# Attention products stage: ten-slot score ring sharing space with the residual buffer, value matmuls split in four pieces, and deeper lookahead of the transposed score matmuls

A Trainium2 kernel in raw Bass, reviewed for correctness before it was run.

## The reference

~~~python
import numpy as np
import jax
import jax.numpy as jnp
def _softmax(x, axis=-1):
    return jax.nn.softmax(x, axis=axis)
def _gelu(x):
    return jax.nn.gelu(x, approximate=True)
def _silu(x):
    return jax.nn.silu(x)
def _sigmoid(x):
    return jax.nn.sigmoid(x)
def _layernorm(x, axis=-1, eps=1e-5):
    m = jnp.mean(x, axis=axis, keepdims=True)
    v = jnp.var(x, axis=axis, keepdims=True)
    return (x - m) / jnp.sqrt(v + eps)
def _scatter_add(tgt, idx, src, axis=0):
    return tgt.at[idx].add(src)
def _segment_sum(src, seg, n):
    return jax.ops.segment_sum(src, seg, n)
kernel_name = 'mk_metaformer_d1_conv_nhwc384_1a5eb8'
def setup_inputs(seed: int = 0):
    np.random.seed(seed)
    _w = jnp.asarray
    def _rec_inputs():
        import jax
        import jax.numpy as jnp
        _gk = jax.random.key(seed)
        x = -0.0005963 + 1.001 * jax.random.normal(jax.random.fold_in(_gk, 1), (8, 32, 32, 384), jnp.float32)
        return x
    x = _rec_inputs()
    def _L0_conv_setup():
        import jax, jax.numpy as jnp
        import numpy as np
        B, H, W, DIM = (8, 32, 32, 384)
        HEAD_DIM = 32
        NUM_HEADS = DIM // HEAD_DIM
        ATTN_DIM = NUM_HEADS * HEAD_DIM
        GP_NUM = 20
        key = jax.random.key(seed)
        k1, k2, k3, k4 = jax.random.split(key, 4)
        x = jax.random.normal(k1, (B, H, W, DIM), dtype=jnp.float32)
        W_qkv = jax.random.normal(k2, (DIM, 3 * ATTN_DIM), dtype=jnp.float32) * DIM ** (-0.5)
        gp_w = jax.random.normal(k3, (GP_NUM, DIM), dtype=jnp.float32) * DIM ** (-0.5)
        t_param = jnp.ones((1,), dtype=jnp.float32)
        W_proj = jax.random.normal(k4, (ATTN_DIM, DIM), dtype=jnp.float32) * ATTN_DIM ** (-0.5)
        return {'x': x, 'W_qkv': W_qkv, 'gp_w': gp_w, 't_param': t_param, 'W_proj': W_proj}
    _L0_conv_all = _L0_conv_setup()
    _L0_conv_in = {k: v for k, v in _L0_conv_all.items() if k in ('W_qkv', 'gp_w', 't_param', 'W_proj', )}
    del _L0_conv_all
    def _L0_ffn_setup():
        import jax, jax.numpy as jnp
        import numpy as np
        D_MODEL = 384
        D_FF = 1536
        key = jax.random.key(seed)
        k_x, k1, k2, k3, k4 = jax.random.split(key, 5)
        std = 0.02
        return {'x': jax.random.normal(k_x, (16, 2048, D_MODEL), dtype=jnp.float32), 'c_fc_1': std * jax.random.normal(k1, (1536, 32), dtype=jnp.float32), 'c_fc_2': std * jax.random.normal(k2, (1, 12), dtype=jnp.float32), 'c_proj_1': std * jax.random.normal(k3, (32, 1536), dtype=jnp.float32), 'c_proj_2': std * jax.random.normal(k4, (12, 1), dtype=jnp.float32)}
    _L0_ffn_all = _L0_ffn_setup()
    _L0_ffn_in = {k: v for k, v in _L0_ffn_all.items() if k in ('c_fc_1', 'c_fc_2', 'c_proj_1', 'c_proj_2', )}
    del _L0_ffn_all
    return {
        "x": x,
        "L0_conv_W_qkv": _L0_conv_in["W_qkv"],
        "L0_conv_gp_w": _L0_conv_in["gp_w"],
        "L0_conv_t_param": _L0_conv_in["t_param"],
        "L0_conv_W_proj": _L0_conv_in["W_proj"],
        "L0_ffn_c_fc_1": _L0_ffn_in["c_fc_1"],
        "L0_ffn_c_fc_2": _L0_ffn_in["c_fc_2"],
        "L0_ffn_c_proj_1": _L0_ffn_in["c_proj_1"],
        "L0_ffn_c_proj_2": _L0_ffn_in["c_proj_2"],
    }
def reference(x, L0_conv_W_qkv, L0_conv_gp_w, L0_conv_t_param, L0_conv_W_proj, L0_ffn_c_fc_1, L0_ffn_c_fc_2, L0_ffn_c_proj_1, L0_ffn_c_proj_2):
    import jax
    import jax.numpy as jnp
    def _L0_conv_ref(x, W_qkv, gp_w, t_param, W_proj):
        import jax, jax.numpy as jnp
        import numpy as np
        B, H, W, DIM = (8, 32, 32, 384)
        HEAD_DIM = 32
        NUM_HEADS = DIM // HEAD_DIM
        ATTN_DIM = NUM_HEADS * HEAD_DIM
        GP_NUM = 20
        b, h, w, c = x.shape
        n = h * w
        scale = HEAD_DIM ** (-0.5)
        qkv = x.reshape(b, n, c) @ W_qkv
        q, k, v = jnp.split(qkv, 3, axis=-1)
        q = q.reshape(b, n, NUM_HEADS, HEAD_DIM).transpose(0, 2, 1, 3)
        k = k.reshape(b, n, NUM_HEADS, HEAD_DIM).transpose(0, 2, 1, 3)
        v = v.reshape(b, n, NUM_HEADS, HEAD_DIM).transpose(0, 2, 1, 3)
        attn = jax.nn.softmax(jnp.einsum('bhnd,bhmd->bhnm', q, k) * scale, axis=-1)
        gp = gp_w.reshape(NUM_HEADS, GP_NUM, HEAD_DIM)
        t = jax.nn.softplus(t_param)[0]
        gw = jax.nn.softmax(jnp.einsum('bhnd,hmd->bhnm', q, gp) / t, axis=-1)
        group_weight = jnp.einsum('bhnm,bhkm->bhnk', gw, gw)
        attn = attn * group_weight
        attn = attn / (attn.sum(axis=2, keepdims=True) + 1e-08)
        out = jnp.einsum('bhnm,bhmd->bhnd', attn, v)
        out = out.transpose(0, 2, 1, 3).reshape(b, h, w, ATTN_DIM)
        return out @ W_proj
    def _L0_ffn_ref(x, c_fc_1, c_fc_2, c_proj_1, c_proj_2):
        import jax, jax.numpy as jnp
        import numpy as np
        D_MODEL = 384
        D_FF = 1536
        w_fc = jnp.kron(c_fc_1, c_fc_2)
        w_proj = jnp.kron(c_proj_1, c_proj_2)
        h = x @ w_fc.T
        h = jax.nn.gelu(h, approximate=False)
        out = h @ w_proj.T
        return out
    def _gn(v, G=32, eps=1e-5):
        B_, H_, W_, C_ = v.shape
        g = v.reshape(B_, H_, W_, G, C_ // G)
        m = jnp.mean(g, axis=(1, 2, 4), keepdims=True)
        s = jnp.var(g, axis=(1, 2, 4), keepdims=True)
        return ((g - m) / jnp.sqrt(s + eps)).reshape(v.shape)
    def _ln_c(v, eps=1e-6):
        m = jnp.mean(v, axis=-1, keepdims=True)
        s = jnp.var(v, axis=-1, keepdims=True)
        return (v - m) / jnp.sqrt(s + eps)
    def _ln_t(v, eps=1e-5):
        m = jnp.mean(v, axis=-1, keepdims=True)
        s = jnp.var(v, axis=-1, keepdims=True)
        return (v - m) / jnp.sqrt(s + eps)
    def _to_tokens(v):
        B_, H_, W_, C_ = v.shape
        return v.reshape(B_, H_ * W_, C_)
    def _from_tokens(t, like):
        return t.reshape(like.shape)
    x = x + _L0_conv_ref(_ln_c(x), L0_conv_W_qkv, L0_conv_gp_w, L0_conv_t_param, L0_conv_W_proj)
    t = _to_tokens(x)
    t = t + _L0_ffn_ref(_ln_t(t), L0_ffn_c_fc_1, L0_ffn_c_fc_2, L0_ffn_c_proj_1, L0_ffn_c_proj_2)
    x = _from_tokens(t, x)
    return x
_drawn_inputs = setup_inputs
def setup_inputs(seed=0):
    import zlib
    import numpy as np
    out = dict(_drawn_inputs(seed))
    spreads = {}
    factors = {'L0_conv_gp_w': 8.0,
     'L0_ffn_c_fc_1': 8.0,
     'L0_ffn_c_fc_2': 8.0,
     'L0_ffn_c_proj_1': 8.0,
     'L0_ffn_c_proj_2': 8.0}
    for name, (base, spread) in spreads.items():
        noise = np.random.default_rng([zlib.crc32(name.encode()), seed]).standard_normal(out[name].shape)
        drawn = base * np.exp(spread * noise) if base else spread * noise
        out[name] = jnp.asarray(drawn.astype(out[name].dtype))
    for name, factor in factors.items():
        out[name] = (out[name] * factor).astype(out[name].dtype)
    return out
~~~

## The kernel before

This version passed the check below.

Parts that the change does not touch are left out, as marked.

~~~python
from contextlib import ExitStack
import concourse.bass as bass
from concourse import mybir
F32 = mybir.dt.float32
F32R = mybir.dt.float32r
ALU = mybir.AluOpType
ACT = mybir.ActivationFunctionType
X = mybir.AxisListType.X
P = 128
BATCH, TOK, DIM = 8, 1024, 384
HEAD_DIM, GP_NUM, FF = 32, 20, 1536
HEADS = DIM // HEAD_DIM
HG = P // HEAD_DIM
GROUPS = HEADS // HG
KC = DIM // P
TT = TOK // P
CH = 512
NC = TOK // CH
KRON = 32
KIN = DIM // KRON
FB = FF // P
NT = HG * TT
SCALE = float(HEAD_DIM) ** -0.5
SPLIT = 3 * HEAD_DIM
AUG = SPLIT + 2
def metaformer_layer(nc, x, w_qkv, w_proj, gp_blocks, t_param, fc1, fc2, p1, p2, out):
    x_t = x.rearrange("b (t p) c -> b t p c", p=P)
    out_t = out.rearrange("b (t p) c -> b t p c", p=P)
    with ExitStack() as ctx:
        def sb(name, shape, dt=F32):
            return ctx.enter_context(nc.sbuf_tensor(name, shape, dt))
        def sem(name):
            return ctx.enter_context(nc.semaphore(name))
        wqkv = sb("wqkv", [P, KC, 3 * DIM])
        wproj = sb("wproj", [P, KC, DIM])
        gpb = sb("gpb", [P, GROUPS, HG * GP_NUM])
        fc1_s = sb("fc1_s", [P, FF], F32R)
        fc2_row = sb("fc2_row", [P, DIM])
        p1_s = sb("p1_s", [P, FB, KRON])
        p2_s = sb("p2_s", [P, DIM])
        ident = sb("ident", [P, P])
        tpar = sb("tpar", [P, 8])
        x_in = sb("x_in", [P, 4, DIM])
        xn_t = sb("xn_t", [P, KC, TOK])
        attn_t = sb("attn_t", [P, GROUPS, TOK])
        y = sb("y", [P, 4, DIM])
        z = sb("z", [P, 4, KRON])
        z_s = sb("z_s", [P, CH], F32R)
        x_stats_s = sb("x_stats_s", [P, TT, 8])
        x_var = sb("x_var", [P, TT])
        x_rstd = sb("x_rstd", [P, TT])
        y_stats_s = sb("y_stats_s", [P, 4, 8])
        y_var = sb("y_var", [P, 4])
        y_rstd = sb("y_rstd", [P, 4])
        minus_half = sb("minus_half", [P, 4])
        eps1 = sb("eps1", [P, 1])
        eps2 = sb("eps2", [P, 4])
        src = sb("src", [P, TOK])
        hi = [sb(f"{n}_hi", [P, TOK], F32R) for n in ("q", "k", "g")]
        lo = [sb(f"{n}_lo", [P, TOK], F32R) for n in ("q", "k", "g")]
        gw = sb("gw", [P, NT, HEAD_DIM])
        gmax = sb("gmax", [P, NT])
        gsum = sb("gsum", [P, NT])
        grec = sb("grec", [P, NT])
        v_s = sb("v_s", [P, TOK])
        q_st = sb("q_st", [AUG, HG, TOK], F32R)
        k_st = sb("k_st", [AUG, HG, TOK], F32R)
        ga_st = sb("ga_st", [SPLIT, HG, TOK], F32R)
        gb_st = sb("gb_st", [SPLIT, HG, TOK], F32R)
        neg_max = sb("neg_max", [P, NT])
        row_sum = sb("row_sum", [P, NT])
        log_sum = sb("log_sum", [P, NT])
        neg_lse = sb("neg_lse", [P, NT])
        lse_hi = sb("lse_hi", [TT, P], F32R)
        lse_lo = sb("lse_lo", [TT, P], F32R)
        attn = sb("attn", [P, 2 * HG, TOK])
        csum = sb("csum", [P, 2, HG])
        crec = sb("crec", [P, 2, HG])
        vc = sb("vc", [P, 2, HG, HEAD_DIM])
        fc1_raw = attn[:, 4:6, :].rearrange("p a n -> p (a n)")[:, 0:FF]
        x_late = attn[:, 0:4, 0:DIM]
        k_src = attn[:, 2 * HG - 1, :]
        yn = attn[:, 0:4, CH:CH + DIM]
        mlp_part = attn[:, 6, CH:2 * CH]
        ps = ctx.enter_context(nc.psum_tensor("ps", [P, 8, CH], F32))
        def wide(slot):
            return ps[:, 2 * slot:2 * slot + 2, :].rearrange("p a n -> p (a n)")
        weights_in, t_in, ident_ok, const_ok = sem("weights_in"), sem("t_in"), sem("ident_ok"), sem("const_ok")
        t_neg, t_exp, t_act, t_dve, fc1_ok = sem("t_neg"), sem("t_exp"), sem("t_act"), sem("t_dve"), sem("fc1_ok")
        x_loaded = [sem("x_loaded0"), sem("x_loaded1")]
        x_stat, x_var_ok, x_rstd_ok, xn_ok = sem("x_stat"), sem("x_var_ok"), sem("x_rstd_ok"), sem("xn_ok")
        side_mm = [sem("side_mm0"), sem("side_mm1")]
        side_free = [sem("side_free0"), sem("side_free1")]
        split_hi, q_split, k_split, g_split = sem("split_hi"), sem("q_split"), sem("k_split"), sem("g_split")
        stacked = [sem(f"stacked{h}") for h in range(HG)]
# ... lines 96 to 98 left out
        lse_in = [sem(f"lse_in{h}") for h in range(HG)]
        st_mm, st_exp, gg_mm, a_ok, c_ok, vc_ok = sem("st_mm"), sem("st_exp"), sem("gg_mm"), sem("a_ok"), sem("c_ok"), sem("vc_ok")
        av_mm, av_ev = sem("av_mm"), sem("av_ev")
        y_in = [sem("y_loaded0"), sem("y_loaded1")]
        pj_mm, y_ok, y_stat, y_var_ok, y_rstd_ok, z_ok = sem("pj_mm"), sem("y_ok"), sem("y_stat"), sem("y_var_ok"), sem("y_rstd_ok"), sem("z_ok")
        z_tp, zh_ok, zl_ok = sem("z_tp"), sem("zh_ok"), sem("zl_ok")
        h_mm, h_ok, p_mm, p_ev, e_mm, out_ok = sem("h_mm"), sem("h_ok"), sem("p_mm"), sem("p_ev"), sem("e_mm"), sem("out_ok")
        stored = [sem("stored0"), sem("stored1")]
        dve_step, pool_step = sem("dve_step"), sem("pool_step")
        passed = {"sp": sem("sp_passed"), "pool": sem("pool_passed"), "dve": sem("dve_passed")}
        def stand_alone(engine, name):
            engine.sem_inc(passed[name], 1)
        def side_work(g, more):
            if g < GROUPS - 1:
                return [(0, "g", 0, 1), (1, "g", 1, 1), (2, "v", 0, 4), (6, "v", 1, 4), (10, "q", 0, 3),
# ... lines 114 to 123 left out
        FIRST = [(0, "x", t, 1) for t in range(TT)] + [(0, w, i, 1) for w in ("q", "logit", "k") for i in range(2)]
        PER_BATCH = [len(side_work(g, True)) for g in range(GROUPS)]
        BEFORE = [sum(PER_BATCH[:g]) for g in range(GROUPS)]
        def side_count(b, g, n):
            if b is None:
                return n // 2
            return len(FIRST) // 2 + b * (sum(PER_BATCH) // 2) + (BEFORE[g] + n) // 2
        def side_bank(b, g, n):
            return n % 2 if b is None else (BEFORE[g] + n) % 2
        def wait_side(engine, signal, b, g, more, what, part):
            work = FIRST if b is None else side_work(g, more)
            n = [w[1:3] for w in work].index((what, part))
            engine.wait_ge(signal[side_bank(b, g, n)], side_count(b, g, n) + 1)
        def run(engine, side, scores, products, post):
            for n, (_, what, part, _) in enumerate(FIRST):
# ... lines 139 to 154 left out
        def _(sp):
# ... lines 156 to 163 left out
            def load_x(b, c):
                sp.dma_start((x_in, x_late)[c][:, :, :], halves(x_t, b, c)).then_inc(x_loaded[c], 16)
            def load_y(b, c):
                sp.wait_ge(stored[c], 16 * b + 1)
                stand_alone(sp, "sp")
                sp.dma_start((y, x_in)[c][:, :, :], halves(x_t, b, c)).then_inc(y_in[c], 16)
# ... lines 170 to 180 left out
            def restack_qk(u, h):
                if h == 0:
                    sp.wait_ge(k_split, u + 1)
                    stand_alone(sp, "sp")
                sp.wait_ge(st_mm, u * NT * NC - NC * (HG - 1 - h) + 1)
                stand_alone(sp, "sp")
                stack_qk(h)
            def g_stacks_free(u):
                sp.wait_ge(g_split, u + 1)
                stand_alone(sp, "sp")
                sp.wait_ge(gg_mm, u * NT + 1)
                stand_alone(sp, "sp")
            def load_lse(b, g, more, h):
                wait_side(sp, side_free, b, g, more, "lse", h)
                stand_alone(sp, "sp")
                for r, part in enumerate((lse_hi, lse_lo)):
                    sp.dma_start(q_st[SPLIT + r:SPLIT + r + 1, h, :].bitcast(F32).rearrange("o (t n) -> o t n", n=P),
                                 part[:, :].bitcast(F32)).then_inc(lse_in[h], 16)
            for c in range(NC):
                load_x(0, c)
            sp.wait_ge(k_split, 1)
            for h in range(HG):
                stack_qk(h)
            def scores(b, g, more):
                u = b * GROUPS + g
                if g > 0:
                    restack_qk(u, 0)
                    if g == GROUPS - 1 and more:
                        sp.wait_ge(av_mm, (u * TT - 1) * NC)
                        stand_alone(sp, "sp")
                        load_x(b + 1, 1)
                    for h in range(1, HG):
                        restack_qk(u, h)
                g_stacks_free(u)
                stack_g(0)
                load_lse(b, g, more, 0)
                stack_g(1)
                stack_g(2)
                load_lse(b, g, more, 1)
                stack_g(3)
                load_lse(b, g, more, 2)
                if g == GROUPS - 2 and more:
                    sp.wait_ge(stored[1], 16 * b + 1)
                    stand_alone(sp, "sp")
                    load_x(b + 1, 0)
                if g == GROUPS - 1:
                    load_y(b, 0)
                    if more:
                        wait_side(sp, side_mm, b, g, more, "x", 3)
                        stand_alone(sp, "sp")
                    load_y(b, 1)
                load_lse(b, g, more, 3)
            def post(b, more):
                if more:
                    for h in range(HG):
                        restack_qk(b * GROUPS + GROUPS, h)
                for c in range(NC):
                    sp.wait_ge(out_ok, b * TT + 4 * c + 5)
                    stand_alone(sp, "sp")
                    sp.dma_start(halves(out_t, b, c), (y, x_in)[c][:, :, :]).then_inc(stored[c], 16)
            run(sp, lambda *a: None, scores, lambda *a: None, post)
            for c in range(NC):
                sp.wait_ge(stored[c], 16 * BATCH + 1)
        @block.gpsimd
        def _(pool):
            pool.memset(ident[:, :], 0.0).then_inc(pool_step, 1)
            pool.sem_inc(vc_ok, 1)
            pool.memset(minus_half[:, :], -0.5).then_inc(pool_step, 1)
            pool.memset(eps1[:, :], 1e-6).then_inc(pool_step, 1)
# ... lines 250 to 272 left out
            def prepare(b, g, more, u):
                for part in range(2):
                    wait_side(pool, side_free, b, g, more, "q", part)
                if b is not None:
                    for h in range(HG):
# ... lines 278 to 282 left out
                for part in range(2):
                    wait_side(pool, side_free, b, g, more, "k", part)
                split(1, k_src, u, 1, k_split)
            for t in range(TT):
                x_inverse_std(0, t)
            prepare(None, 0, True, 0)
            def scores(b, g, more):
                u = b * GROUPS + g
                for part in range(2):
                    wait_side(pool, side_free, b, g, more, "g", part)
                split(2, src, u, 2, g_split)
                if g == GROUPS - 1 and more:
                    for t in range(4, TT):
                        x_inverse_std(b + 1, t)
                if more or g < GROUPS - 1:
                    prepare(b, g, more, u + 1)
            def products(b, g, more):
                u = b * GROUPS + g
                for part in range(2):
                    wait_side(pool, side_free, b, g, more, "v", part)
                for m in range(TT):
                    pool.wait_ge(c_ok, u * TT + m + 1)
                    if m >= 2:
                        pool.wait_ge(av_mm, (u * TT + m - 1) * NC)
                    pool.tensor_tensor(vc[:, m % 2, :, :],
                                       v_s[:, m * P:(m + 1) * P].rearrange("p (h d) -> p h d", h=HG),
                                       crec[:, m % 2, :].unsqueeze(2).broadcast_to([P, HG, HEAD_DIM]),
                                       ALU.mult).then_inc(vc_ok, 1)
                    if g == GROUPS - 2 and more and 1 <= m <= 4:
                        x_inverse_std(b + 1, m - 1)
            def post(b, more):
                for c in range(NC):
                    n = b * NC + c
                    pool.wait_ge(y_stat, 4 * n + 4)
                    pool.tensor_tensor(y_var[:, :], y_stats_s[:, :, 7], eps2[:, :], ALU.add).then_inc(y_var_ok, 1)
                    pool.wait_ge(y_var_ok, n + 1)
                    pool.tensor_tensor(y_rstd[:, :], y_var[:, :], minus_half[:, :], ALU.pow).then_inc(y_rstd_ok, 1)
            run(pool, lambda *a: None, scores, products, post)
        @block.scalar
        def _(act):
# ... lines 323 to 328 left out
            def side(b, g, more, n, what, part, u):
                bank = side_bank(b, g, n)
                psb = ps[:, 6 + bank, :]
                half = slice(part * CH, (part + 1) * CH)
                if what == "logit":
                    if part == 1:
                        for w in range(2):
                            wait_side(act, side_free, b, g, more, "logit", w)
                        if b is None:
                            act.wait_ge(t_dve, 4)
                        act.activation(gw[:, :, 0:GP_NUM], gw[:, :, 0:GP_NUM], ACT.Exp,
                                       scale=tpar[:, 6:7]).then_inc(g_exp, 1)
                    return
                if what == "lse":
                    return
                act.wait_ge(side_mm[bank], side_count(b, g, n) + 1)
                if what == "x":
                    act.copy(xn_t[:, :, part * P:(part + 1) * P],
                             psb[:, 0:DIM].rearrange("p (k n) -> p k n", k=KC)).then_inc(side_free[bank], 1)
                elif what == "q":
                    if part == 0 and b is not None:
                        act.wait_ge(g_split, u)
                    act.mul(src[:, half], psb, SCALE).then_inc(side_free[bank], 1)
                elif what == "k":
                    act.copy(k_src[:, half], psb).then_inc(side_free[bank], 1)
                elif what == "v":
                    act.copy(v_s[:, half], psb).then_inc(side_free[bank], 1)
                elif what == "g":
                    if part == 0:
                        act.wait_ge(q_split, u)
                    act.copy(src[:, half], psb).then_inc(side_free[bank], 1)
            def take_output(b, g):
                act.wait_ge(av_mm, (b * GROUPS + g + 1) * TT * NC)
                act.copy(attn_t[:, g, :], wide(3)).then_inc(av_ev, 1)
            def scores(b, g, more):
                u = b * GROUPS + g
                for i in range(NT):
                    act.wait_ge(s_max, u * NT + i + 1)
                    act.activation(wide(i % 3), wide(i % 3), ACT.Exp, bias=neg_max[:, i:i + 1],
                                   accum_out=row_sum[:, i:i + 1]).then_inc(s_exp, 1)
                    if i == 0 and g > 0:
                        take_output(b, g - 1)
                    if i % TT == TT - 1:
                        h = i // TT
                        act.wait_ge(s_exp, u * NT + i + 1)
                        act.activation(log_sum[:, TT * h:TT * (h + 1)], row_sum[:, TT * h:TT * (h + 1)],
                                       ACT.Ln).then_inc(s_log, 1)
                    between(lambda what: 1 if what == "logit" else -1, i, side, b, g, more, u)
            def products(b, g, more):
                u = b * GROUPS + g
                for i in range(NT):
                    for c in range(NC):
                        act.wait_ge(st_mm, (u * NT + i) * NC + c + 2)
                        if i >= 2 * HG and i % HG == 0 and c == 0:
                            act.wait_ge(av_mm, (u * TT + i // HG - 1) * NC)
                        if i == 2 * HG - 1 and c == 0 and (more or g < GROUPS - 1):
                            act.wait_ge(k_split, u + 2)
                        act.activation(attn[:, i % (2 * HG), c * CH:(c + 1) * CH], ps[:, c, :],
                                       ACT.Exp).then_inc(st_exp, 1)
            def post(b, more):
                take_output(b, GROUPS - 1)
                act.preload_act_table(ACT.Gelu)
                for c in range(NC):
                    bc = b * NC + c
                    act.wait_ge(z_tp, bc + 1)
                    act.copy(z_s[0:KRON, :], ps[0:KRON, 0, :]).then_inc(zh_ok, 1)
                    act.copy(z_s[2 * KRON:3 * KRON, :], ps[0:KRON, 0, :]).then_inc(zh_ok, 1)
                    for f in range(FB):
                        act.wait_ge(h_mm, bc * FB + f + 1)
                        if f >= 2 * HG:
                            act.wait_ge(p_mm, bc * KC + f // 4 - 1)
                        act.activation(attn[:, f % (2 * HG), 0:CH], ps[:, 1 + f % 2, :], ACT.Gelu).then_inc(h_ok, 1)
                    act.wait_ge(p_mm, (bc + 1) * KC)
                    act.copy(mlp_part[:, :], ps[:, 3, :]).then_inc(p_ev, 1)
                act.preload_act_table_set("natural_log_exp_and_others")
            run(act, side, scores, products, post)
        @block.tensor
        def _(pe):
# ... lines 407 to 412 left out
            def side(b, g, more, n, what, part, u, step, steps):
                bank = side_bank(b, g, n)
                psb = ps[:, 6 + bank, :]
                if step == 0 and not (b is None and n < 2):
                    pe.wait_ge(side_free[bank], side_count(b, g, n))
                gn = 0 if b is None else (g + 1) % GROUPS
                if what == "x":
                    pe.wait_ge(xn_ok, (part + 1) if b is None else (b + 1) * TT + part + 1)
                    tile = (x_in, x_late)[part // 4][:, part % 4, :]
                    for k in range(KC):
                        mm = pe.transpose(psb[:, k * P:(k + 1) * P], tile[:, k * P:(k + 1) * P], ident[:, :])
                elif what in ("q", "k"):
                    if what == "q" and part == 0 and gn == 0 and step == 0:
                        for t in (TT - 2, TT - 1):
                            wait_side(pe, side_free, b, g, more, "x", t)
                    col = (what == "k") * DIM + gn * P
                    for k in range(KC * step // steps, KC * (step + 1) // steps):
                        mm = pe.matmul(psb, wqkv[:, k, col:col + P], xn_t[:, k, part * CH:(part + 1) * CH],
                                       start=(k == 0), stop=(k == KC - 1))
                elif what == "v":
                    for i in range(4 * step // steps, 4 * (step + 1) // steps):
                        t = 4 * part + i
                        for k in range(KC):
                            mm = pe.matmul(psb[:, i * P:(i + 1) * P], xn_t[:, k, t * P:(t + 1) * P],
                                           wqkv[:, k, 2 * DIM + g * P:2 * DIM + (g + 1) * P],
                                           start=(k == 0), stop=(k == KC - 1))
                elif what == "logit":
                    w = HG * GP_NUM
                    if part == 0:
                        for half in range(2):
                            wait_side(pe, side_free, b, g, more, "q", half)
                    for i in range(4):
                        t = 4 * part + i
                        mm = pe.matmul(psb[:, i * w:(i + 1) * w], src[:, t * P:(t + 1) * P], gpb[:, gn, :],
                                       start=True, stop=True)
                elif what == "g":
                    if part == 0:
                        pe.wait_ge(g_ok, u)
                    for i in range(4):
                        t = 4 * part + i
                        mm = pe.transpose(psb[:, i * P:(i + 1) * P],
                                          gw[:, HG * t:HG * (t + 1), :].rearrange("p h m -> p (h m)"), ident[:, :])
                elif what == "lse":
                    pe.wait_ge(lse_ok, (u - 1) * HG + part + 1)
                    mm = pe.transpose(psb[0:TT, 0:P], neg_lse[:, TT * part:TT * (part + 1)], ident[:, :])
                if step == steps - 1:
                    mm.then_inc(side_mm[bank], 1)
            def side_steps(b, g, more, i, u):
                for n, (at, what, part, length) in enumerate(side_work(g, more)):
                    if at <= i < at + length:
                        side(b, g, more, n, what, part, u + 1, i - at, length)
            def weigh_values(b, g, m, c):
                pe.wait_ge(vc_ok, (b * GROUPS + g) * TT + m + 2)
                for h in range(HG):
                    mm = pe.matmul(ps[HEAD_DIM * h:HEAD_DIM * (h + 1), 6 + c, :], vc[:, m % 2, h, :],
                                   attn[:, HG * (m % 2) + h, c * CH:(c + 1) * CH],
                                   start=(m == 0), stop=(m == TT - 1))
                mm.then_inc(av_mm, 1)
            def scores(b, g, more):
                u = b * GROUPS + g
                for i in range(NT):
                    h, t = i // TT, i % TT
                    if t == 0:
                        pe.wait_ge(stacked[h], (u + 1) * 6 * 16)
                    if i >= 3:
                        pe.wait_ge(s_exp, u * NT + i - 2)
                    elif g > 0 and i == 0:
                        pe.wait_ge(st_exp, u * NT * NC)
                    elif g > 0:
                        pe.wait_ge(a_ok, u * NT + i - 2)
                    for c in range(NC):
                        mm = pe.matmul(ps[:, 2 * (i % 3) + c, :], q_st[0:SPLIT, h, t * P:(t + 1) * P],
                                       k_st[0:SPLIT, h, c * CH:(c + 1) * CH], start=True, stop=True)
                    mm.then_inc(s_mm, 1)
                    if i == 1:
                        if g > 0:
                            for c in range(NC):
                                weigh_values(b, g - 1, TT - 1, c)
                            pe.wait_ge(av_ev, u + 1)
                        else:
                            pe.wait_ge(out_ok, b * TT + 1)
                        side_steps(b, g, more, 0, u)
                    if i >= 1:
                        side_steps(b, g, more, i, u)
                side_steps(b, g, more, NT, u)
            def products(b, g, more):
                u = b * GROUPS + g
                pe.wait_ge(s_exp, (u + 1) * NT)
                pe.wait_ge(g_stacked, (u + 1) * 6 * HG * 16)
                def transposed(i):
# ... lines 503 to 505 left out
                    for c in range(NC):
                        if i >= 1:
                            pe.wait_ge(st_exp, (u * NT + i - 1) * NC + c + 1)
                        pe.matmul(ps[:, c, :], k_st[:, h, m * P:(m + 1) * P], q_st[:, h, c * CH:(c + 1) * CH],
                                  start=True, stop=True).then_inc(st_mm, 1)
                def group_weights(i):
                    m, h = i // HG, i % HG
                    if i >= 2:
                        pe.wait_ge(a_ok, u * NT + i - 1)
                    for c in range(NC):
                        mm = pe.matmul(ps[:, 2 + NC * (i % 2) + c, :], ga_st[:, h, m * P:(m + 1) * P],
                                       gb_st[:, h, c * CH:(c + 1) * CH], start=True, stop=True)
                    mm.then_inc(gg_mm, 1)
                transposed(0)
                for i in range(NT):
                    if i + 1 < NT:
                        transposed(i + 1)
                    group_weights(i)
                    m, h = i // HG, i % HG
                    if m > 0 and h >= 2:
                        if m == 1 and h == 2:
                            for n in (len(side_work(g, more)) - 2, len(side_work(g, more)) - 1):
                                pe.wait_ge(side_free[side_bank(b, g, n)], side_count(b, g, n) + 1)
                        weigh_values(b, g, m - 1, h - 2)
            def post(b, more):
                def project(c):
                    for i in range(4):
                        t = 4 * c + i
                        for k in range(KC):
                            mm = pe.matmul(ps[:, 4 * c + i, 0:DIM], attn_t[:, k, t * P:(t + 1) * P], wproj[:, k, :],
                                           start=(k == 0), stop=(k == KC - 1))
                        mm.then_inc(pj_mm, 1)
                def transpose_z(c):
                    pe.wait_ge(z_ok, b * NC + c + 1)
                    for i in range(4):
                        mm = pe.transpose(ps[0:KRON, 0, i * P:(i + 1) * P], z[:, i, :], ident[:, :])
                    mm.then_inc(z_tp, 1)
                def mlp(c):
                    bc = b * NC + c
                    pe.wait_ge(zh_ok, 2 * (bc + 1))
                    pe.wait_ge(zl_ok, 2 * (bc + 1))
                    def mlp_out(r):
                        pe.wait_ge(h_ok, bc * FB + 4 * r + 4)
                        for j in range(4):
                            f = 4 * r + j
                            mm = pe.matmul(ps[KRON * j:KRON * (j + 1), 3, :], p1_s[:, f, :],
                                           attn[:, f % (2 * HG), 0:CH], start=(r == 0), stop=(r == FB // 4 - 1))
                        mm.then_inc(p_mm, 1)
                    for f in range(FB):
                        if f >= 2:
                            pe.wait_ge(h_ok, bc * FB + f - 1)
                        pe.matmul(ps[:, 1 + f % 2, :], fc1_s[:, f * P:(f + 1) * P], z_s[:, :],
                                  start=True, stop=True).then_inc(h_mm, 1)
                        if f % 4 == 1 and f > 4:
                            mlp_out(f // 4 - 1)
                    mlp_out(FB // 4 - 1)
                def spread(c):
                    pe.wait_ge(p_ev, b * NC + c + 1)
                    for i in range(4):
                        pe.matmul(ps[:, 4 + i, 0:DIM], mlp_part[:, i * P:(i + 1) * P], p2_s[:, :],
                                  start=True, stop=True).then_inc(e_mm, 1)
                for c in range(NC):
                    weigh_values(b, GROUPS - 1, TT - 1, c)
                pe.wait_ge(av_ev, (b + 1) * GROUPS + 1)
                project(0)
                project(1)
                transpose_z(0)
                mlp(0)
                transpose_z(1)
                pe.wait_ge(y_ok, b * TT + 8)
                spread(0)
                mlp(1)
                pe.wait_ge(out_ok, b * TT + 5)
                spread(1)
            for n, (_, what, part, _) in enumerate(FIRST):
                side(None, 0, True, n, what, part, 0, 0, 1)
            run(pe, lambda *a: None, scores, products, post)
        @block.vector
        def _(dve):
            dve.memset(k_st[SPLIT:AUG, :, :].bitcast(F32), 1.0).then_inc(const_ok, 1)
            dve.sem_inc(out_ok, 1)
            dve.wait_ge(t_in, 16)
            dve.tensor_scalar(tpar[:, 7:8], tpar[:, 0:1], -1.0, None, ALU.mult).then_inc(t_neg, 1)
            dve.wait_ge(t_neg, 1)
            dve.tensor_tensor(tpar[:, 1:2], tpar[:, 0:1], tpar[:, 7:8], ALU.min).then_inc(t_dve, 1)
            dve.wait_ge(t_act, 1)
            dve.scalar_tensor_tensor(tpar[:, 4:5], tpar[:, 0:1], 0.0, tpar[:, 3:4], ALU.max, ALU.add).then_inc(t_dve, 1)
            dve.wait_ge(t_dve, 2)
            dve.tensor_scalar(tpar[:, 5:6], tpar[:, 4:5], SCALE, None, ALU.mult).then_inc(t_dve, 1)
            dve.wait_ge(t_dve, 3)
            dve.reciprocal(tpar[:, 6:7], tpar[:, 5:6]).then_inc(t_dve, 1)
# ... lines 597 to 617 left out
            def side(b, g, more, n, what, part, u):
# ... lines 619 to 624 left out
                elif what == "logit":
                    dve.wait_ge(side_mm[bank], side_count(b, g, n) + 1)
                    w = NT // 2
                    logits = psb[:, 0:w * GP_NUM].rearrange("p (a m) -> p a m", m=GP_NUM)
                    step(dve.tensor_reduce(gmax[:, w * part:w * (part + 1)], logits, X, ALU.max))
                    dve.tensor_tensor(gw[:, w * part:w * (part + 1), 0:GP_NUM], logits,
                                      gmax[:, w * part:w * (part + 1)].unsqueeze(2).broadcast_to([P, w, GP_NUM]),
                                      ALU.subtract).then_inc(side_free[bank], 1)
                elif what == "k" and part == 0:
                    dve.wait_ge(g_exp, u + 1)
                    step(dve.tensor_reduce(gsum[:, :], gw[:, :, 0:GP_NUM], X, ALU.add))
                    dve.reciprocal(grec[:, :], gsum[:, :]).then_inc(g_rec, 1)
                elif what == "lse":
                    dve.wait_ge(side_mm[bank], side_count(b, g, n) + 1)
                    if part > 0:
                        dve.wait_ge(lse_in[part - 1], u * 32)
                    dve.tensor_copy(lse_hi[:, :], psb[0:TT, 0:P]).then_inc(lse_hi_ok, 1)
                    dve.wait_ge(lse_hi_ok, (u - 1) * HG + part + 1)
                    dve.tensor_tensor(lse_lo[:, :], psb[0:TT, 0:P], lse_hi[:, :].bitcast(F32),
                                      ALU.subtract).then_inc(side_free[bank], 1)
            def scores(b, g, more):
                u = b * GROUPS + g
# ... lines 647 to 651 left out
                for i in range(NT):
                    dve.wait_ge(s_mm, u * NT + i + 1)
                    dve.tensor_reduce(neg_max[:, i:i + 1], wide(i % 3), X, ALU.max, negate=True).then_inc(s_max, 1)
                    if i % TT == 2 and i > TT:
                        lse(i // TT - 1)
                    if g == GROUPS - 1 and more:
                        if 6 <= i <= 9:
                            x_stats(b + 1, i - 2)
                        if 8 <= i <= 11:
                            norm_x(b + 1, i - 4)
                    between(lambda what: 2 if what == "k" else 0, i, side, b, g, more, u)
                lse(HG - 1)
                between(lambda what: 0, NT, side, b, g, more, u)
            def products(b, g, more):
                u = b * GROUPS + g
                def inverse_sums(m):
                    dve.wait_ge(a_ok, u * NT + HG * (m + 1))
                    if m >= 2:
                        dve.wait_ge(vc_ok, u * TT + m)
                    dve.reciprocal(crec[:, m % 2, :], csum[:, m % 2, :]).then_inc(c_ok, 1)
                for i in range(NT):
                    m, h = i // HG, i % HG
                    dve.wait_ge(st_exp, (u * NT + i + 1) * NC)
                    dve.wait_ge(gg_mm, u * NT + i + 2)
                    a = attn[:, i % (2 * HG), :]
                    dve.tensor_tensor_reduce(a, wide(1 + i % 2), a, 1.0, 1e-8, ALU.mult, ALU.add,
                                             csum[:, m % 2, h:h + 1]).then_inc(a_ok, 1)
                    if m > 0 and h == 0:
                        inverse_sums(m - 1)
                    if g == GROUPS - 2 and more and h == 2:
                        if 1 <= m <= 4:
                            x_stats(b + 1, m - 1)
                        if 2 <= m <= 5:
                            norm_x(b + 1, m - 2)
                inverse_sums(TT - 1)
            def post(b, more):
                def residual(c):
# ... lines 689 to 691 left out
                    for i in range(4):
                        dve.wait_ge(pj_mm, bc * 4 + i + 1)
                        dve.tensor_tensor(yt[:, i, :], ps[:, 4 * c + i, 0:DIM], yt[:, i, :], ALU.add).then_inc(y_ok, 1)
                    for i in range(4):
                        dve.wait_ge(y_ok, bc * 4 + i + 1)
                        mark(dve.bn_stats(y_stats_s[:, i, 0:6], yt[:, i, :]))
                    settle()
                    stand_alone(dve, "dve")
                    for i in range(4):
                        dve.bn_aggr(y_stats_s[:, i, 6:8], y_stats_s[:, i, 0:6]).then_inc(y_stat, 1)
# ... lines 702 to 717 left out
                def output(c):
                    yt = (y, x_in)[c]
                    for i in range(4):
                        dve.wait_ge(e_mm, b * TT + 4 * c + i + 1)
                        dve.tensor_tensor(yt[:, i, :], ps[:, 4 + i, 0:DIM], yt[:, i, :], ALU.add).then_inc(out_ok, 1)
                residual(0)
                split_z(0)
# ... lines 725 to 741 left out
def kernel(x, L0_conv_W_qkv, L0_conv_gp_w, L0_conv_t_param, L0_conv_W_proj,
# ... lines 743 to 756 left out
    arrays = {
# ... lines 758 to 762 left out
        "fc1": np.ascontiguousarray(np.tile(np.asarray(L0_ffn_c_fc_1).T, (4, 1))),
        "fc2": np.ascontiguousarray(np.broadcast_to(np.tile(np.asarray(L0_ffn_c_fc_2)[0], KRON), (P, DIM))),
# ... lines 765 to 768 left out
    args = [nc.dram_tensor(name, a.shape, mybir.dt.from_np(a.dtype), kind="ExternalInput").ap()
            for name, a in arrays.items()]
    args.append(nc.dram_tensor("out", (BATCH, TOK, DIM), F32, kind="ExternalOutput").ap())
# ... lines 772 to 775 left out
~~~

## The change

The change lets the tensor engine run up to three transposed score tiles ahead of the group-weight tile in work, so that the scalar engine's exponentials are less often the limit. For that, `attn` grows from eight to ten slots, and the space is paid for by placing `y` in the two new slots. The value matmuls are cut from two 512-column halves into four 256-column pieces, one issued per trip, to spread them evenly between the other matmuls. The waits on `av_mm`, the load of `y` and the writes of `k_src` are adjusted to the new counts and the new sharing.

~~~diff
--- before.py
+++ after.py
@@ -15,8 +15,11 @@
 KC = DIM // P
 TT = TOK // P
 CH = 512
 NC = TOK // CH
+RING = 10
+PIECES = 4
+PW = TOK // PIECES
 KRON = 32
 KIN = DIM // KRON
 FB = FF // P
 NT = HG * TT
@@ -42,9 +45,8 @@
         tpar = sb("tpar", [P, 8])
         x_in = sb("x_in", [P, 4, DIM])
         xn_t = sb("xn_t", [P, KC, TOK])
         attn_t = sb("attn_t", [P, GROUPS, TOK])
-        y = sb("y", [P, 4, DIM])
         z = sb("z", [P, 4, KRON])
         z_s = sb("z_s", [P, CH], F32R)
         x_stats_s = sb("x_stats_s", [P, TT, 8])
         x_var = sb("x_var", [P, TT])
@@ -72,15 +74,16 @@
         log_sum = sb("log_sum", [P, NT])
         neg_lse = sb("neg_lse", [P, NT])
         lse_hi = sb("lse_hi", [TT, P], F32R)
         lse_lo = sb("lse_lo", [TT, P], F32R)
-        attn = sb("attn", [P, 2 * HG, TOK])
+        attn = sb("attn", [P, RING, TOK])
         csum = sb("csum", [P, 2, HG])
         crec = sb("crec", [P, 2, HG])
         vc = sb("vc", [P, 2, HG, HEAD_DIM])
         fc1_raw = attn[:, 4:6, :].rearrange("p a n -> p (a n)")[:, 0:FF]
         x_late = attn[:, 0:4, 0:DIM]
-        k_src = attn[:, 2 * HG - 1, :]
+        k_src = attn[:, RING - 1, :]
+        y = attn[:, 2 * HG:RING, :].rearrange("p a n -> p (a n)")[:, 0:4 * DIM].rearrange("p (i n) -> p i n", n=DIM)
         yn = attn[:, 0:4, CH:CH + DIM]
         mlp_part = attn[:, 6, CH:2 * CH]
         ps = ctx.enter_context(nc.psum_tensor("ps", [P, 8, CH], F32))
         def wide(slot):
@@ -205,9 +208,9 @@
                 u = b * GROUPS + g
                 if g > 0:
                     restack_qk(u, 0)
                     if g == GROUPS - 1 and more:
-                        sp.wait_ge(av_mm, (u * TT - 1) * NC)
+                        sp.wait_ge(av_mm, (u * TT - 1) * PIECES)
                         stand_alone(sp, "sp")
                         load_x(b + 1, 1)
                     for h in range(1, HG):
                         restack_qk(u, h)
@@ -223,15 +226,17 @@
                     sp.wait_ge(stored[1], 16 * b + 1)
                     stand_alone(sp, "sp")
                     load_x(b + 1, 0)
                 if g == GROUPS - 1:
-                    load_y(b, 0)
                     if more:
                         wait_side(sp, side_mm, b, g, more, "x", 3)
                         stand_alone(sp, "sp")
                     load_y(b, 1)
                 load_lse(b, g, more, 3)
             def post(b, more):
+                sp.wait_ge(av_mm, (b + 1) * GROUPS * TT * PIECES)
+                stand_alone(sp, "sp")
+                load_y(b, 0)
                 if more:
                     for h in range(HG):
                         restack_qk(b * GROUPS + GROUPS, h)
                 for c in range(NC):
@@ -302,9 +307,9 @@
                     wait_side(pool, side_free, b, g, more, "v", part)
                 for m in range(TT):
                     pool.wait_ge(c_ok, u * TT + m + 1)
                     if m >= 2:
-                        pool.wait_ge(av_mm, (u * TT + m - 1) * NC)
+                        pool.wait_ge(av_mm, (u * TT + m - 1) * PIECES)
                     pool.tensor_tensor(vc[:, m % 2, :, :],
                                        v_s[:, m * P:(m + 1) * P].rearrange("p (h d) -> p h d", h=HG),
                                        crec[:, m % 2, :].unsqueeze(2).broadcast_to([P, HG, HEAD_DIM]),
                                        ALU.mult).then_inc(vc_ok, 1)
@@ -349,17 +354,19 @@
                     if part == 0 and b is not None:
                         act.wait_ge(g_split, u)
                     act.mul(src[:, half], psb, SCALE).then_inc(side_free[bank], 1)
                 elif what == "k":
+                    if b is not None and g == 0:
+                        act.wait_ge(stored[0], 16 * b + 1)
                     act.copy(k_src[:, half], psb).then_inc(side_free[bank], 1)
                 elif what == "v":
                     act.copy(v_s[:, half], psb).then_inc(side_free[bank], 1)
                 elif what == "g":
                     if part == 0:
                         act.wait_ge(q_split, u)
                     act.copy(src[:, half], psb).then_inc(side_free[bank], 1)
             def take_output(b, g):
-                act.wait_ge(av_mm, (b * GROUPS + g + 1) * TT * NC)
+                act.wait_ge(av_mm, (b * GROUPS + g + 1) * TT * PIECES)
                 act.copy(attn_t[:, g, :], wide(3)).then_inc(av_ev, 1)
             def scores(b, g, more):
                 u = b * GROUPS + g
                 for i in range(NT):
@@ -378,13 +385,13 @@
                 u = b * GROUPS + g
                 for i in range(NT):
                     for c in range(NC):
                         act.wait_ge(st_mm, (u * NT + i) * NC + c + 2)
-                        if i >= 2 * HG and i % HG == 0 and c == 0:
-                            act.wait_ge(av_mm, (u * TT + i // HG - 1) * NC)
-                        if i == 2 * HG - 1 and c == 0 and (more or g < GROUPS - 1):
+                        if i >= RING and (i - RING) % HG == 0 and c == 0:
+                            act.wait_ge(av_mm, (u * TT + (i - RING) // HG + 1) * PIECES)
+                        if i == RING - 1 and c == 0 and (more or g < GROUPS - 1):
                             act.wait_ge(k_split, u + 2)
-                        act.activation(attn[:, i % (2 * HG), c * CH:(c + 1) * CH], ps[:, c, :],
+                        act.activation(attn[:, i % RING, c * CH:(c + 1) * CH], ps[:, c, :],
                                        ACT.Exp).then_inc(st_exp, 1)
             def post(b, more):
                 take_output(b, GROUPS - 1)
                 act.preload_act_table(ACT.Gelu)
@@ -460,14 +467,18 @@
             def side_steps(b, g, more, i, u):
                 for n, (at, what, part, length) in enumerate(side_work(g, more)):
                     if at <= i < at + length:
                         side(b, g, more, n, what, part, u + 1, i - at, length)
-            def weigh_values(b, g, m, c):
-                pe.wait_ge(vc_ok, (b * GROUPS + g) * TT + m + 2)
+            def weigh_values(b, g, more, m, p):
+                if m == 0 and p == 0:
+                    for n in (len(side_work(g, more)) - 2, len(side_work(g, more)) - 1):
+                        pe.wait_ge(side_free[side_bank(b, g, n)], side_count(b, g, n) + 1)
+                if p == 0:
+                    pe.wait_ge(vc_ok, (b * GROUPS + g) * TT + m + 2)
                 for h in range(HG):
-                    mm = pe.matmul(ps[HEAD_DIM * h:HEAD_DIM * (h + 1), 6 + c, :], vc[:, m % 2, h, :],
-                                   attn[:, HG * (m % 2) + h, c * CH:(c + 1) * CH],
-                                   start=(m == 0), stop=(m == TT - 1))
+                    mm = pe.matmul(wide(3)[HEAD_DIM * h:HEAD_DIM * (h + 1), p * PW:(p + 1) * PW], vc[:, m % 2, h, :],
+                                   attn[:, (HG * m + h) % RING, p * PW:(p + 1) * PW],
+                                   start=(m == 0 and p % 2 == 0), stop=(m == TT - 1 and p % 2 == 1))
                 mm.then_inc(av_mm, 1)
             def scores(b, g, more):
                 u = b * GROUPS + g
                 for i in range(NT):
@@ -485,10 +496,10 @@
                                        k_st[0:SPLIT, h, c * CH:(c + 1) * CH], start=True, stop=True)
                     mm.then_inc(s_mm, 1)
                     if i == 1:
                         if g > 0:
-                            for c in range(NC):
-                                weigh_values(b, g - 1, TT - 1, c)
+                            for p in range(PIECES):
+                                weigh_values(b, g - 1, True, TT - 1, p)
                             pe.wait_ge(av_ev, u + 1)
                         else:
                             pe.wait_ge(out_ok, b * TT + 1)
                         side_steps(b, g, more, 0, u)
@@ -516,18 +527,19 @@
                         mm = pe.matmul(ps[:, 2 + NC * (i % 2) + c, :], ga_st[:, h, m * P:(m + 1) * P],
                                        gb_st[:, h, c * CH:(c + 1) * CH], start=True, stop=True)
                     mm.then_inc(gg_mm, 1)
                 transposed(0)
+                ahead = 1
                 for i in range(NT):
-                    if i + 1 < NT:
-                        transposed(i + 1)
                     group_weights(i)
-                    m, h = i // HG, i % HG
-                    if m > 0 and h >= 2:
-                        if m == 1 and h == 2:
-                            for n in (len(side_work(g, more)) - 2, len(side_work(g, more)) - 1):
-                                pe.wait_ge(side_free[side_bank(b, g, n)], side_count(b, g, n) + 1)
-                        weigh_values(b, g, m - 1, h - 2)
+                    while ahead < min(i + (2 if i < 2 else 3 if i < 4 else 4), NT):
+                        transposed(ahead)
+                        ahead += 1
+                    n = i - HG - 2
+                    if n >= 0:
+                        weigh_values(b, g, more, n // PIECES, n % PIECES)
+                for n in range(NT - HG - 2, NT - HG):
+                    weigh_values(b, g, more, n // PIECES, n % PIECES)
             def post(b, more):
                 def project(c):
                     for i in range(4):
                         t = 4 * c + i
@@ -563,10 +575,10 @@
                     pe.wait_ge(p_ev, b * NC + c + 1)
                     for i in range(4):
                         pe.matmul(ps[:, 4 + i, 0:DIM], mlp_part[:, i * P:(i + 1) * P], p2_s[:, :],
                                   start=True, stop=True).then_inc(e_mm, 1)
-                for c in range(NC):
-                    weigh_values(b, GROUPS - 1, TT - 1, c)
+                for p in range(PIECES):
+                    weigh_values(b, GROUPS - 1, more, TT - 1, p)
                 pe.wait_ge(av_ev, (b + 1) * GROUPS + 1)
                 project(0)
                 project(1)
                 transpose_z(0)
@@ -672,9 +684,9 @@
                 for i in range(NT):
                     m, h = i // HG, i % HG
                     dve.wait_ge(st_exp, (u * NT + i + 1) * NC)
                     dve.wait_ge(gg_mm, u * NT + i + 2)
-                    a = attn[:, i % (2 * HG), :]
+                    a = attn[:, i % RING, :]
                     dve.tensor_tensor_reduce(a, wide(1 + i % 2), a, 1.0, 1e-8, ALU.mult, ALU.add,
                                              csum[:, m % 2, h:h + 1]).then_inc(a_ok, 1)
                     if m > 0 and h == 0:
                         inverse_sums(m - 1)
~~~

## The check

The check is the build for the chip, then a run in the instruction-level simulator with its race detector on. The run must end, and the outputs must be finite and agree with the reference within bounds. The ways it can end:

A. it passes
B. a data race: two accesses to the same memory (SBUF, PSUM or DRAM) that nothing orders, a PSUM bank conflict among them
C. a semaphore race: a wait that different increments can meet, or an increment or clear that is not ordered with a wait and can change what the wait sees
D. deadlock or hang: instructions wait on each other for ever, whether the build finds the cycle, the simulator stops, or the run times out
E. NaN or inf turns up in an output or on the way
F. wrong values: finite, but they differ from the reference by more than the check allows
G. a read of memory that was never written or still holds another tile's data, or an access out of bounds
H. the build refuses the kernel: no space, an operand or instruction that the hardware rules do not allow, or a check of the builder such as low-precision accumulation
I. the chip stops the program with an error

## The review, before the run

**Lookahead against the ring (least trusted).** In `products`, PE runs `group_weights(i)`, then the `while ahead < min(i + ..., NT)` loop, then `weigh_values` for `n = i - HG - 2`, which is `i - 6`. From i = 4 on, the loop issues up to `transposed(i + 3)`. The trips for u = 0 are:

- i = 6: transposed(9), then piece n = 0 (m = 0, p = 0).
- i = 7: transposed(10), then n = 1. `av_mm` reaches 2.
- i = 8: transposed(11) comes first, and n = 2 only after it.
- i = 9: n = 3 would follow, which completes m = 0.

`transposed(11)`, c = 0, waits `st_exp >= (u * NT + i - 1) * NC + c + 1` = 21. That is ACT's exponential for i = 10, c = 0.

Before that exponential, ACT executes `act.wait_ge(av_mm, (u * TT + (i - RING) // HG + 1) * PIECES)`, which is 4 for i = 10. Slot 10 % 10 = 0 still holds the i = 0 tile that m = 0 must read.

At that point `av_mm` is 2, and the two missing increments stand behind `transposed(11)` in PE's in-order stream. ACT has made 20 increments of `st_exp` and needs two more pieces. PE needs the 21st increment to issue them. Neither can move.

A hidden initial increment does not rescue it. DVE waits `st_exp >= (u * NT + i + 1) * NC` and `take_output` waits `av_mm` at the exact total, so both counters start at zero. A separate ACT wait for each half would not help either: c = 1 needs pieces 2 and 3, and PE has not issued them.

The old order was safe. It issued only `transposed(i + 1)`, and m = 0 was weighed at i = 6 and 7, before `transposed(9)` at i = 8 needed the exponential of i = 8. With ten slots, only a one-tile lead works with the present lag of the pieces.

**A second fault, later.** SP waits `av_mm >= (u * TT - 1) * PIECES` and then loads `x_late`, which is `attn[:, 0:4, 0:DIM]`. This leaves m = 7 of the previous unit unread. With eight slots, m = 7 lay in slots 4..7. With ten, i = 28..31 lie in slots 8, 9, 0 and 1. The DMA would overwrite slots 0 and 1 with nothing ordering it after `weigh_values(..., TT - 1, p)`. This is a race at u = 2, but the run stops in u = 0.

**Checked and found safe.**

- Slot reuse by ACT: at i = 10 + 4k it waits for all pieces of m = k, which covers the four old tiles exactly.
- `vc` reuse: Pool waits `(u * TT + m - 1) * PIECES`, so m - 2 is done.
- PSUM bits: `start` is set on p = 0 and 2 only. It clears one bank in quadrant h. Pieces 1 and 3 find clear bits and overwrite, then accumulate. This matches the Trainium skill's "PSUM — Partial Sum Buffer" page, where the first flagged matmul clears the bank for its quadrants and later groups use disjoint columns. Each 256-column piece stays in one bank.
- Banks 6 and 7 against side work: the `side_free` waits moved into m = 0, p = 0, still at i = 6.
- `y` over slots 8 and 9: `load_y(b, 0)` waits for all of the batch's `av_mm`. Writes of `k_src` in the next batch at g = 0 wait on `stored[0]`. The MLP uses slots 0..7 only.
- `k_src` in slot 9: ACT waits `k_split` at `i == RING - 1`.
- Space: the visible tensors come to about 208,800 bytes per partition before and 210,850 after. The Trainium skill's "SBUF — State Buffer" page gives about 208 KiB usable (212,992 bytes), so it fits.
- Shapes and dtypes: `y` is a contiguous 1536-element view, and the matmul operands keep their types.

Chances: A 2%, B 5%, C 1%, D 89%, E 0.5%, F 1%, G 0.5%, H 1%, I 0%.

Forecast: D

## The result

The version deadlocked.

~~~text
DeadlockException: Deadlock detected!
simulate(): machine quiescent with 10 timeline(s) still parked — deadlock:
  core 0 I-10991: parked on DeviceAcquire { device: Engine { engine: DVE, component: WAIT_STAGE }, role: OTHER, parts: DeviceParts { mask: 65535, mode: 0 } }
  core 0 I-1615: parked on SemWait { wait: SyncWait { sync_type: semaphore, id: 147, ant_name: Some("av_mm"), wait_mode: sem_ge_reg, wait_value: None, wait_reg: Some("Activation_tmp_1612") }, receive_overhead_ns: 8 }
  core 0 I-1617: parked on DeviceAcquire { device: Engine { engine: Activation, component: WAIT_STAGE }, role: OTHER, parts: DeviceParts { mask: 65535, mode: 0 } }
  core 0 I-165: parked on SemWait { wait: SyncWait { sync_type: semaphore, id: 141, ant_name: Some("st_mm"), wait_mode: sem_ge_reg, wait_value: None, wait_reg: Some("SP_tmp_162") }, receive_overhead_ns: 0 }
  core 0 I-4345: parked on DeviceAcquire { device: Engine { engine: PE, component: WAIT_STAGE }, role: OTHER, parts: DeviceParts { mask: 65535, mode: 0 } }
  core 0 I-4345: parked on SemWait { wait: SyncWait { sync_type: semaphore, id: 142, ant_name: Some("st_exp"), wait_mode: sem_ge_reg, wait_value: None, wait_reg: Some("PE_tmp_4342") }, receive_overhead_ns: 29 }
  core 0 I-4347: parked on DeviceAcquire { device: Engine { engine: PE, component: WAIT_STAGE }, role: OTHER, parts: DeviceParts { mask: 65535, mode: 0 } }
  core 0 I-824: parked on SemWait { wait: SyncWait { sync_type: semaphore, id: 145, ant_name: Some("c_ok"), wait_mode: sem_ge_reg, wait_value: None, wait_reg: Some("Pool_tmp_820") }, receive_overhead_ns: 8 }
  core 0 I-8772: parked on SemWait { wait: SyncWait { sync_type: semaphore, id: 143, ant_name: Some("gg_mm"), wait_mode: sem_ge_reg, wait_value: None, wait_reg: Some("DVE_tmp_8558") }, receive_overhead_ns: 7 }
  core 0 I-8774: parked on DeviceAcquire { device: Engine { engine: DVE, component: WAIT_STAGE }, role: OTHER, parts: DeviceParts { mask: 65535, mode: 0 } }
  Core 0: PE waits for ACT, ACT waits for PE.
  The program has branches, so an instruction said to be still to come may never run.
  Core 0: PE is stuck at I-4345 (Matmult, kernel.py:520): st_exp (Sem142) is 20 and must be >= 21. ACT I-1505 (Activation, kernel.py:393) adds 1 on each pass of its loop, and ACT is stuck in that loop at I-1615; 383 more instructions would add to it.
  Core 0: ACT is stuck at I-1615 (Activation, kernel.py:393): av_mm (Sem147) is 2 and must be >= 4. PE I-4319 (Matmult, kernel.py:478) adds 1 on each pass of its loop, and PE is stuck in that loop at I-4345; 191 more instructions would add to it.
[cut]
~~~

## The repair

A later version passed the same check. Against the failing version:

~~~diff
--- before.py
+++ after.py
@@ -73,20 +73,20 @@
         row_sum = sb("row_sum", [P, NT])
         log_sum = sb("log_sum", [P, NT])
         neg_lse = sb("neg_lse", [P, NT])
         lse_hi = sb("lse_hi", [TT, P], F32R)
         lse_lo = sb("lse_lo", [TT, P], F32R)
         attn = sb("attn", [P, RING, TOK])
         csum = sb("csum", [P, 2, HG])
         crec = sb("crec", [P, 2, HG])
         vc = sb("vc", [P, 2, HG, HEAD_DIM])
-        fc1_raw = attn[:, 4:6, :].rearrange("p a n -> p (a n)")[:, 0:FF]
-        x_late = attn[:, 0:4, 0:DIM]
+        fc1_raw = attn[:, 6:8, :].rearrange("p a n -> p (a n)")[:, 0:FF]
+        x_late = attn[:, 2:6, 0:DIM]
         k_src = attn[:, RING - 1, :]
         y = attn[:, 2 * HG:RING, :].rearrange("p a n -> p (a n)")[:, 0:4 * DIM].rearrange("p (i n) -> p i n", n=DIM)
         yn = attn[:, 0:4, CH:CH + DIM]
         mlp_part = attn[:, 6, CH:2 * CH]
         ps = ctx.enter_context(nc.psum_tensor("ps", [P, 8, CH], F32))
         def wide(slot):
             return ps[:, 2 * slot:2 * slot + 2, :].rearrange("p a n -> p (a n)")
         weights_in, t_in, ident_ok, const_ok = sem("weights_in"), sem("t_in"), sem("ident_ok"), sem("const_ok")
         t_neg, t_exp, t_act, t_dve, fc1_ok = sem("t_neg"), sem("t_exp"), sem("t_act"), sem("t_dve"), sem("fc1_ok")
@@ -525,24 +525,26 @@
                         pe.wait_ge(a_ok, u * NT + i - 1)
                     for c in range(NC):
                         mm = pe.matmul(ps[:, 2 + NC * (i % 2) + c, :], ga_st[:, h, m * P:(m + 1) * P],
                                        gb_st[:, h, c * CH:(c + 1) * CH], start=True, stop=True)
                     mm.then_inc(gg_mm, 1)
                 transposed(0)
                 ahead = 1
                 for i in range(NT):
                     group_weights(i)
-                    while ahead < min(i + (2 if i < 2 else 3 if i < 4 else 4), NT):
+                    n = i - HG - 2
+                    if n >= 0 and n % PIECES > 0:
+                        weigh_values(b, g, more, n // PIECES, n % PIECES)
+                    while ahead < min(i + (2 if i < 2 else 3), NT):
                         transposed(ahead)
                         ahead += 1
-                    n = i - HG - 2
-                    if n >= 0:
-                        weigh_values(b, g, more, n // PIECES, n % PIECES)
+                    if n >= 0 and n % PIECES == 0:
+                        weigh_values(b, g, more, n // PIECES, 0)
                 for n in range(NT - HG - 2, NT - HG):
                     weigh_values(b, g, more, n // PIECES, n % PIECES)
             def post(b, more):
                 def project(c):
                     for i in range(4):
                         t = 4 * c + i
                         for k in range(KC):
                             mm = pe.matmul(ps[:, 4 * c + i, 0:DIM], attn_t[:, k, t * P:(t + 1) * P], wproj[:, k, :],
                                            start=(k == 0), stop=(k == KC - 1))
~~~

## Which parts matter

Each of these was run through the same check:

- only the part of the repair at lines 82 to 83 (from `fc1_raw = attn[:, 4:6, :].rearrange("p a n -> p (a n)")[:, 0:FF]`) of the failing version: deadlocked, as before
- only the part of the repair at lines 534 to 539 (from `while ahead < min(i + (2 if i < 2 else 3 if i < 4 else 4), NT):`) of the failing version: failed with a data race ("RaceCondition: Single-core race (core 0) / WRITE(attn) without proper synchronization with prior op WRITE(attn) which is DVE instruction #288, but this WRITE is only synchronized with DVE instructions through #287. The current op is SDMA packets on HWDGE queue of SP (qSPDynamicHW) engines 0,1,2,3,4,5,6,7,8,9,10,11,12,13,14,15 (#129 on engine 0). / Prior Instruction I-9346 : DVE TENSOR_TENSOR_REDUCE wait:S[gg_mm]>=R[DVE_tmp_9099] out=[dt.float32@attn_set:[[10240, 128], [1, 1024]], dt.float32@csum_set+6:[[8, 128], [1, 1]]] in=[dt.float32@ps_set+1024:[[4096")

## Why

**The cycle.** The cause is in `products` on PE. In each trip the loop `while ahead < min(i + (2 if i < 2 else 3 if i < 4 else 4), NT):` runs before the value piece `n = i - HG - 2`, and PE executes both in order. In u = 0:

- Trip 6: `transposed(9)`, then piece 0.
- Trip 7: `transposed(10)`, then piece 1. `av_mm` is 2.
- Trip 8: `group_weights(8)`, then `transposed(11)`. Piece 2 follows it, and piece 3 belongs to trip 9.

The waiter on PE is the c = 0 matmul of `transposed(11)`. It stands before pieces 2 and 3 and needs `st_exp >= (0 + 11 - 1) * 2 + 0 + 1`, which is 21.

The 21st increment comes from ACT's exponential of tile 10, c = 0. Just before it, ACT executes `act.wait_ge(av_mm, (u * TT + (i - RING) // HG + 1) * PIECES)`, which is 4. Tile 10 goes into slot 0, and all four pieces of m = 0 must first have read tile 0 there.

So PE waits for ACT's exponential, and ACT waits for pieces that stand behind PE's wait. The tool prints these values: "st_exp (Sem142) is 20 and must be >= 21" and "av_mm (Sem147) is 2 and must be >= 4". DVE (`gg_mm`), Pool (`c_ok`) and SP (`st_mm`) wait on counters that this stop holds back.

**The repair of the deadlock.** Lines 534 to 539 lower the lead to two tiles and issue pieces 1 to 3 of each group before the lookahead loop. `transposed(11)` now falls in trip 9, where piece 3 is issued first, so `av_mm` reaches 4. The pattern repeats: `transposed(15)` falls in trip 13, behind piece 7, and ACT's wait for tile 14 is 8.

By count both halves are needed (neither alone was run). The old lead with the new order gives 3 pieces before `transposed(11)`. The new lead with the old order also gives 3. The margin is exact. Keeping piece 0 behind the loop is not needed to break the cycle; no run shows what it gains.

**The second fault.** Lines 82 to 83 do not touch the deadlock: with them alone the run "deadlocked, as before". They cure a race that the deadlock hid. With lines 534 to 539 alone the run ended in a race on `attn` between an SP DMA and a DVE `tensor_tensor_reduce`.

That instruction's operands identify its tile. Its output starts at offset 0 of `attn` (slot 0), it writes `csum` element 6 (m odd, h = 2), and it reads PSUM offset 1024 (`wide(1)`, i even). Only tile 30 fits. Among the SP writes to `attn` shown, only `load_x` into `x_late` covers slot 0.

SP waits `(u * TT - 1) * PIECES`, which covers m up to 6. In a ring of ten, tiles 28 to 31 of m = 7 lie in slots 8, 9, 0 and 1. The repair moves `x_late` to slots 2 to 5, which hold tiles 22 to 25, already consumed at that wait. `fc1_raw` moves to slots 6 and 7 because it would otherwise overlap the new `x_late`. Both parts of the repair are needed: each alone failed, and the two together passed. The move of `fc1_raw` was not run apart from that of `x_late`.

The printed part of the message does not name the batch that raced.

## On a chip

The program would hang on a chip too: by the code both waits can never be met, and the Trainium skill's "Debugging Trainium Hangs" page lists an unsatisfiable set of semaphore waits as a cause of kernel hangs. With only the deadlock removed, the unordered DMA into slots 0 and 1 could replace attention data still in use; that rests on the code, and no chip run is shown.

## The review in hindsight

The review was right, in both letter and cause. The deciding step was listing PE's program order trip by trip and putting numbers on both waits: `transposed(11)` needs `st_exp` 21, ACT's tile 10 needs `av_mm` 4, and only two pieces precede. The tool printed the same values, with `st_exp` at the 20 that the review counted.

Its second fault also proved real once the deadlock was removed. It named the read by `weigh_values` as the other side of the race, while the detector reported DVE's write of tile 30 in slot 0. Both follow from m = 7 lying in slots 8, 9, 0 and 1 under a wait that covers m only up to 6.

One sentence was too strong: "With ten slots, only a one-tile lead works with the present lag of the pieces." The repair keeps `n = i - HG - 2` and runs a two-tile lead by issuing pieces 1 to 3 before the lookahead loop. The review treated the order within a trip as fixed. Counting pieces before `transposed(11)` in trip 9 with the order reversed would have given four.

## What to carry to other kernels

When a producer is made to run further ahead over a ring of slots, write the in-order stream of the engine that both runs ahead and frees slots, and count the frees that precede each wait. Lead, slots, lag of the consumer and order within one trip all enter the count. When the number of slots changes, recompute where the last tiles of a unit land, and recheck every other buffer laid over those slots against the waits that guard it. A deadlock can hide a later race, so one cured failure does not clear the rest of the change.
